# A change to a kernel

A Trainium2 kernel in raw Bass. Each change is traced through the code before it is run; then its result is given, and at the end why.

## The inputs

The reference program's inputs, by name, type and shape:

~~~text
x: float32 [2, 1024, 256]
cond_256: float32 [2, 64]
mask_SxS_bk1: bool [1024, 1024]
L0_cond_rms_w: float32 [256]
L0_cond_wg_W: float32 [256, 8]
L0_cond_wg_b: float32 [8]
L0_cond_gg_W: float32 [64, 8]
L0_cond_gg_b: float32 [8]
L0_cond_W1: float32 [8, 256, 512]
L0_cond_b1: float32 [8, 512]
L0_cond_W2: float32 [8, 512, 512]
L0_cond_b2: float32 [8, 512]
L0_cond_W3: float32 [8, 512, 256]
L0_cond_b3: float32 [8, 256]
L0_attn_Wqkv: float32 [256, 768]
L0_attn_bqkv: float32 [768]
L0_attn_Wg: float32 [256, 682]
L0_attn_bg: float32 [682]
L0_attn_Wu: float32 [256, 682]
L0_attn_bu: float32 [682]
L0_attn_Wd: float32 [682, 256]
L0_attn_bd: float32 [256]
L0_attn_g1: float32 [256]
L0_attn_b1: float32 [256]
L0_attn_g2: float32 [256]
L0_attn_b2: float32 [256]
L0_cond2_Wq: float32 [256, 256]
L0_cond2_Wk: float32 [256, 256]
L0_cond2_Wv: float32 [256, 256]
L0_cond2_Wo: float32 [256, 256]
L0_cond2_rms_scale: float32 [256]
L0_cond2_Wc: float32 [512, 64]
L0_cond2_bc: float32 [512]
L0_ffn_gate_w: float32 [16, 256]
L0_ffn_w_gate: float32 [16, 256, 128]
L0_ffn_w_up: float32 [16, 256, 128]
L0_ffn_w_down: float32 [16, 128, 256]
L0_ffn_sw_gate: float32 [256, 128]
L0_ffn_sw_up: float32 [256, 128]
L0_ffn_sw_down: float32 [128, 256]
~~~

## The kernel

This version passes the check below. Parts that the changes do not touch are left out, as marked.

~~~python
from contextlib import ExitStack
import concourse.bass as bass
from concourse import mybir
ALU = mybir.AluOpType
ACT = mybir.ActivationFunctionType
F32 = mybir.dt.float32
F32R = mybir.dt.float32r
BF16 = mybir.dt.bfloat16
I32 = mybir.dt.int32
U32 = mybir.dt.uint32
U8 = mybir.dt.uint8
# ... lines 12 to 17 stand in the diff
    def __init__(self, eng, sem):
        self.eng, self.sem, self.base, self.k = eng, sem, 0, 0
    def on(self, eng):
        self.eng = eng
        return self
    def link(self, ins):
        self.k += 1
        ins.then_inc(self.sem, 1)
        self.eng.wait_ge(self.sem, self.base + self.k)
def adaln_block(nc, d, out):
    T, D = d["x"].shape
    B = d["cond"].shape[0]
    S = T // B
    C = d["cond"].shape[1]
    NT, KC, G = T // P, D // P, T // GT
    TG = GT // P
    NB = NT // B
    E1, _, M1 = d["W1"].shape
    MC = M1 // P
# ... lines 37 to 39 left out
    E2, _, H2 = d["w_gate"].shape
    HD = 16
    NH = D // HD
    HC = NH // KC
    VW = HD + 2
    LW = D + 2
    QT = S // P
    with ExitStack() as ctx:
        def sem(name):
            return ctx.enter_context(nc.semaphore(name))
        def sb(name, shape, dt=F32):
            return ctx.enter_context(nc.sbuf_tensor(name, shape, dt))
        ps = [ctx.enter_context(nc.psum_tensor(f"bank{i}", [P, GT], F32)) for i in range(8)]
        ident = sb("ident", [P, P])
        act_hi = sb("act_hi", [P, KC, T], F32R)
# ... lines 55 to 61 stand in the diff
        x_tok = d["x"].rearrange("(i p) d -> p i d", p=P)
        def transpose_stage(src):
            n0 = turns_done[0]
            turns_done[0] += KC * G
            with nc.Block() as block:
                @block.tensor
                def _(pe):
# ... lines 69 to 77 left out
                def _(act):
                    for u in range(KC * G):
                        k, g = u % KC, u // KC
                        act.wait_ge(turned, n0 + u + 1)
                        act.activation(act_hi[:, k, g * GT:(g + 1) * GT], ps[u % 4][:, :],
                                       ACT.Copy).then_inc(hi_done, 1)
                @block.vector
                def _(dve):
                    for u in range(KC * G):
                        k, g = u % KC, u // KC
                        sl = slice(g * GT, (g + 1) * GT)
                        dve.wait_ge(hi_done, n0 + u + 1)
                        dve.tensor_tensor(act_lo[:, k, sl], ps[u % 4][:, :], act_hi[:, k, sl],
                                          ALU.subtract).then_inc(lo_done, 1)
        def norm_rows(chain, act_req, act_ack, n_done, var_ap, tmp, eps, scale=1.0):
            chain.link(chain.eng.tensor_scalar(tmp, var_ap, scale, eps, ALU.mult, ALU.add))
            chain.eng.tensor_copy(tmp, tmp).then_inc(act_req, 1)
            chain.eng.wait_ge(act_ack, n_done)
            chain.link(chain.eng.reciprocal(tmp, tmp))
        def stage_gate1():
            loaded, tok_in, w_in = [sem(f"g1_xT{g}") for g in range(G)], sem("g1_x"), sem("g1_w")
# ... lines 99 to 104 stand in the diff
                    return st.enter_context(nc.sbuf_tensor(name, shape, dt))
                xT = sbl("g1_xTraw", [P, KC, T])
                xk = sbl("g1_xtok", [P, NT, D])
                junk = sbl("g1_junk", [P, D])
                wg = sbl("g1_wg", [P, KC, E1])
                rw = sbl("g1_rw", [P, KC])
                wgh, wgl = sbl("g1_wgh", [P, KC, E1], F32R), sbl("g1_wgl", [P, KC, E1], F32R)
                bia, bib = sbl("g1_ba", [P, E1]), sbl("g1_bb", [P, E1])
                gg = sbl("g1_gg", [C, E1])
                cT, cTb = sbl("g1_cT", [C, B]), sbl("g1_cTb", [C, B, P])
                ss, r = sbl("g1_ss", [P, NT]), sbl("g1_r", [P, NT])
# ... lines 116 to 123 stand in the diff
                    for g in range(G):
                        sp.dma_start(xT[:, :, g * GT:(g + 1) * GT],
                                     d["xT"].rearrange("(k p) t -> p k t", p=P)[:, :, g * GT:(g + 1) * GT]).then_inc(loaded[g], 16)
                    sp.dma_start(wg[:, :, :], d["wg_W"].rearrange("(k p) e -> p k e", p=P)).then_inc(w_in, 16)
                    sp.dma_start(rw[:, :], d["rms_w_cols"]).then_inc(w_in, 16)
                    sp.dma_start(bia[:, :], d["wg_b"].partition_broadcast(P)).then_inc(w_in, 16)
# ... lines 130 to 135 stand in the diff
                    pool.wait_ge(idn, 1)
                    pool.affine_select(out=ident[:, :], in_=ident[:, :], compare_op=ALU.not_equal, fill=1.0,
# ... lines 138 to 143 stand in the diff
                    act.wait_ge(tok_in, 16)
                    for i in range(NT):
                        if i:
                            act.wait_ge(sq, i)
                        act.activation(junk[:, :], xk[:, i, :], ACT.Square,
                                       accum_out=ss[:, i:i + 1]).then_inc(sq, 1)
                    act.wait_ge(root_in, 1)
# ... lines 151 to 154 left out
                def _(dve):
# ... lines 156 to 160 left out
                    dve.tensor_tensor(wgl[:, :, :], wg[:, :, :], wgh[:, :, :], ALU.subtract).then_inc(wready, 1)
                    dve.tensor_copy(cTb[:, :, :], cT[:, :].unsqueeze(2).to_broadcast([C, B, P])).then_inc(wready, 1)
# ... lines 163 to 181 left out
                    dve.tensor_tensor(z[:, :, :], z[:, :, :], mx[:, :].unsqueeze(2).to_broadcast([P, NT, E1]),
                                      ALU.subtract).then_inc(ein, 1)
                    dve.wait_ge(eout, 1)
                    ch.link(dve.tensor_reduce(sm[:, :], w8[:, :, :], AX.X, ALU.add))
                    ch.link(dve.reciprocal(sm[:, :], sm[:, :]))
                    ch.link(dve.tensor_tensor(w8[:, :, :], w8[:, :, :],
                                              sm[:, :].unsqueeze(2).to_broadcast([P, NT, E1]), ALU.mult))
                    for i in range(NT):
                        last = dve.max(top[:, i, :], w8[:, i, :])
                    ch.link(last)
                    for i in range(NT):
                        last = dve.max_index(idx[:, i, :], top[:, i, :], w8[:, i, :])
# ... lines 194 to 206 stand in the diff
                    for b in range(B):
                        last = pe.matmul(ps[1][:, b * E1:(b + 1) * E1], cTb[:, b, :], gg[:, :], start=True, stop=True)
                    last.then_inc(cbias, 1)
                    w2 = (wgh, wgl)
                    for i in range(NT):
                        if i % TG == 0:
                            pe.wait_ge(asplit, i // TG + 1)
                        for n, (k, (a, b)) in enumerate((k, p) for k in range(KC) for p in PASSES):
# ... lines 215 to 388 stand in the diff
                dve.tensor_tensor(lo, raw, hi, ALU.subtract).then_inc(done, 1)
        def stage_linear_attention():
            kvh = [ctx.enter_context(nc.sbuf_tensor(f"la_kv{h}", [P, B, KC, LW], F32R)) for h in "hl"]
            w_in, wsp = sem("la_win"), sem("la_wsplit")
            qps, qu, qm, qe = sem("la_qps"), sem("la_qu"), sem("la_qm"), sem("la_qe")
            kps, kt, ke, ks = sem("la_kps"), sem("la_kt"), sem("la_ke"), sem("la_ks")
            kvps, kvs, ones = sem("la_kvps"), sem("la_kvs"), sem("la_ones")
            with ExitStack() as st:
                def sbl(name, shape, dt=F32):
                    return st.enter_context(nc.sbuf_tensor(name, shape, dt))
# ... lines 399 to 407 left out
                def _(sp):
                    sp.dma_start(raw[:, :, :], d["Wqkv"].rearrange("(k p) n -> p k n", p=P)).then_inc(w_in, 16)
                    sp.dma_start(bq[:, :], d["bq_cols"]).then_inc(w_in, 16)
                    sp.dma_start(bkv[:, :], d["bqkv"][D:3 * D].partition_broadcast(P)).then_inc(w_in, 16)
                @block.tensor
                def _(pe):
# ... lines 414 to 430 left out
                    for i in range(NT):
# ... lines 432 to 434 left out
                        b0, first, fin = i // NB, i % NB == 0, i % NB == NB - 1
# ... lines 436 to 444 left out
                def _(act):
                    act.wait_ge(w_in, 48)
                    for n in range(NQ):
# ... lines 448 to 450 left out
                        act.activation(qu_sb[:, n % 2, :], ps[n % 2][:, :], ACT.Identity,
                                       bias=bq[:, n % KC:n % KC + 1]).then_inc(qu, 1)
# ... lines 453 to 466 left out
                def _(dve):
# ... lines 468 to 497 left out
                    for b in range(B):
                        dve.wait_ge(kvps, (b + 1) * NB)
                        for c in range(KC):
                            bank = ps[4 + 2 * (b % 2) + c][:, 0:LW]
# ... lines 502 to 504 left out
        def layer_norm(ch, dve, act_sems, src, stats, mv, rstd, gb, n_done, eps=1e-5):
# ... lines 506 to 520 left out
        def stage_linear_out(kvh):
            nps, nuse = sem("lo_ps"), sem("lo_used")
            req, ack, gin = sem("lo_req"), sem("lo_ack"), sem("lo_gin")
            with ExitStack() as st:
                def sbl(name, shape, dt=F32):
                    return st.enter_context(nc.sbuf_tensor(name, shape, dt))
# ... lines 527 to 531 left out
                def _(sp):
                    for n, name in enumerate(("g1", "be1")):
                        sp.dma_start(gb[:, n, :], d[name].partition_broadcast(P)).then_inc(gin, 16)
# ... lines 535 to 544 left out
                def _(act):
                    act.wait_ge(req, 1)
                    act.activation(rstd[:, :], rstd[:, :], ACT.Sqrt).then_inc(ack, 1)
# ... lines 548 to 559 left out
        def stage_feed_forward():
            w_in, wsp = sem("ff_win"), sem("ff_wsplit")
# ... lines 562 to 565 left out
            with ExitStack() as st:
                def sbl(name, shape, dt=F32):
                    return st.enter_context(nc.sbuf_tensor(name, shape, dt))
# ... lines 569 to 699 left out
                def _(sp):
                    for g in range(G):
                        sp.dma_start(xk[:, g * TG:(g + 1) * TG, :], x_tok[:, g * TG:(g + 1) * TG, :]).then_inc(xin[g], 16)
                @block.vector
                def _(dve):
                    for g in range(G):
                        sl = slice(g * TG, (g + 1) * TG)
                        dve.wait_ge(xin[g], 16)
                        dve.tensor_tensor(y[:, sl, :], y[:, sl, :], xk[:, sl, :], ALU.add).then_inc(radd, 1)
# ... lines 709 to 713 left out
                def sbl(name, shape, dt=F32):
                    return st.enter_context(nc.sbuf_tensor(name, shape, dt))
# ... lines 716 to 726 left out
                def _(sp):
                    for n, name in enumerate(("WqT", "WkT", "WvT")):
                        sp.dma_start(raw[:, n, :, :], d[name].rearrange("(k p) n -> p k n", p=P)).then_inc(w_in, 16)
                    sp.dma_start(m32[:, :, :], d["mask"].rearrange("(q p) t -> p q t", p=P)).then_inc(m_in, 16)
                @block.gpsimd
                def _(pool):
                    pool.memset(one[:, :], 1.0).then_inc(cset, 1)
                    pool.iota(rank[:, :], pattern=[[1, QT]], base=0, channel_multiplier=0,
                              allow_small_or_imprecise_dtypes=True).then_inc(cset, 1)
# ... lines 736 to 814 left out
        def stage_attention(kT, v_tok, n_live, live_at, mbias, pen, identb):
            names = ("dve", "built", "sps", "sub", "pex", "ptps", "ptev", "pvps", "pvuse", "alpha", "alex", "init", "used")
            dch, built, sps, sub, pex, ptps, ptev, pvps, pvuse, alpha, alex, init, used = (sem(f"at_{x}") for x in names)
            with ExitStack() as st:
                def sbl(name, shape, dt=F32):
                    return st.enter_context(nc.sbuf_tensor(name, shape, dt))
# ... lines 821 to 833 left out
                NSTEP = QT * KC
# ... lines 835 to 988 left out
                def sbl(name, shape, dt=F32):
                    return st.enter_context(nc.sbuf_tensor(name, shape, dt))
# ... lines 991 to 1000 left out
                def _(sp):
                    sp.dma_start(raw[:, :, :], d["WoT"].rearrange("(k p) n -> p k n", p=P)).then_inc(w_in, 16)
                    sp.dma_start(wc[:, :], d["WcT"]).then_inc(cin, 16)
                    sp.dma_start(cT[:, :], d["condT"]).then_inc(cin, 16)
                    sp.dma_start(bc[:, :], d["bc"].partition_broadcast(P)).then_inc(cin, 16)
                    sp.dma_start(rs[:, :], d["rms_scale"].partition_broadcast(P)).then_inc(cin, 16)
# ... lines 1007 to 1059 left out
                def sbl(name, shape, dt=F32):
                    return st.enter_context(nc.sbuf_tensor(name, shape, dt))
# ... lines 1062 to 1069 left out
                def _(sp):
                    sp.dma_start(gw[:, :], d["gate_w"]).then_inc(gin, 16)
# ... lines 1072 to 1129 left out
        def stage_experts2(comb):
            names = ("wsp", "dve", "hps", "sil", "h32", "hhi", "hsp", "ops", "used", "out")
            win = [sem(f"e2_win{n}") for n in range(2)]
            wsp, dch, hps, sil, h32d, hhi, hsp, ops, used, stored = (sem(f"e2_{x}") for x in names)
            LAG = 2
            NE = E2 + 1
            NW = 2 * KC * H2 + D
# ... lines 1137 to 1139 left out
            with ExitStack() as st:
                def sbl(name, shape, dt=F32):
                    return st.enter_context(nc.sbuf_tensor(name, shape, dt))
# ... lines 1143 to 1148 left out
                def _(sp):
                    def load(e, slot):
                        for name, o, c, n in (("w_gate", 0, KC, H2), ("w_up", OU, KC, H2), ("w_down", OD, 1, D)):
                            src = d[name].rearrange("e (c p) n -> p e c n", p=P)[:, bass.ds(e, 1), :, :]
                            sp.dma_start(raw[:, slot, o:o + c * n].rearrange("p (a c n) -> p a c n", a=1, c=c),
                                         src).then_inc(win[slot], 16)
# ... lines 1155 to 1170 left out
                def _(pe):
                    def up(s, step, e):
                        par, g = (s // G) % 2, s % G
# ... lines 1174 to 1182 left out
                    def down(s, step):
                        par = (s // G) % 2
# ... lines 1185 to 1212 left out
                def _(act):
                    act.nop().then_inc(sil, 2)
                    def body(s, step, *_):
                        if s is None:
                            return
                        act.wait_ge(hps, 2 * step + 1)
                        act.wait_ge(h32d, step + 1)
                        act.activation(sl_sb[:, s % 2, :], ps[s % 2][:, :], ACT.Silu).then_inc(sil, 1)
                    hidden_steps(act, body)
                @block.gpsimd
                def _(pool):
                    def body(s, step, *_):
                        if s is None:
                            return
                        pool.wait_ge(hhi, step + 1)
                        pool.tensor_tensor(hh[1][:, s % HS, :], h32[:, s % 2, :], hh[0][:, s % HS, :],
                                           ALU.subtract).then_inc(hsp, 1)
                    hidden_steps(pool, body)
                @block.vector
                def _(dve):
# ... lines 1233 to 1241 left out
                    def body(s, step, out_s, t, last_turn):
                        if s is not None:
                            dve.wait_ge(sil, step + 3)
                            dve.wait_ge(hps, 2 * step + 2)
                            if out_s is not None:
                                dve.wait_ge(hsp, step - 1)
                            dve.tensor_tensor(h32[:, s % 2, :], ps[2 + s % 2][:, :], sl_sb[:, s % 2, :],
                                              ALU.mult).then_inc(h32d, 1)
                            dve.wait_ge(h32d, step + 3)
                            dve.tensor_copy(hh[0][:, s % HS, :], h32[:, s % 2, :]).then_inc(hhi, 1)
                        if out_s is not None:
                            g = out_s % G
                            first = (step - LAG) * TG
                            for j in range(TG):
                                i = g * TG + j
                                dve.wait_ge(ops, first + j + 1)
                                dve.wait_ge(used, first + 1)
                                dve.scalar_tensor_tensor(out=y[:, i, :], in0=ps[4 + j][:, 0:D],
                                                         scalar=comb[:, i, bass.ds(2 * t + out_s // G, 1)],
                                                         in1=y[:, i, :], op0=ALU.mult, op1=ALU.add).then_inc(used, 1)
                            if g == G - 1 and s is not None:
                                par = out_s // G
                                if not (last_turn and par):
                                    chains[par].base, chains[par].k = t + 1, 0
                                    split(par, t + 2, chains[par])
# ... lines 1267 to 1272 stand in the diff
        stage_linear_out(kvh)
        transpose_stage(y)
        stage_feed_forward()
        stage_residual()
        transpose_stage(y)
        v_tok = sb("v_tok", [P, NT, D])
        with ExitStack() as st:
            def sbm(name, shape, dt=F32):
                return st.enter_context(nc.sbuf_tensor(name, shape, dt))
# ... lines 1282 to 1331 left out
~~~

## The check

Each version is built for the chip and then run in the instruction-level simulator with its race detector on. The run must end, and the outputs must be finite and agree with the reference within bounds. A version can fail by a data race, a semaphore race, a deadlock, NaN or inf, wrong values, a read of memory that it has not written, or a refusal by the build. The simulator fills memory that was never written with NaN and refuses most reads of bytes that still belong to an earlier tile.

## Change 1, to the kernel above

~~~diff
--- before.py
+++ after.py
@@ -12,6 +12,7 @@
 AX = mybir.AxisListType
 P = 128
 GT = 512
+ET = 256
 PASSES = ((0, 0), (0, 1), (1, 0))
 MASKED = -1e30
 class Chain:
@@ -55,7 +56,13 @@
         act_lo = sb("act_lo", [P, KC, T], F32R)
         actT = (act_hi, act_lo)
         y = sb("y", [P, NT, D])
-        cw = sb("cw", [P, NT, E1])
+        TILES = 2 * T // ET + 2 * (E1 - 2) + 2
+        LONG = (TILES + T // ET) * ET
+        x_rows = nc.dram_tensor("x_rows", [LONG, D], F32, kind="Internal").ap()
+        y_rows = nc.dram_tensor("y_rows", [LONG, D], F32, kind="Internal").ap()
+        top2 = sb("top2", [P, NT, 8])
+        place = sb("place", [P, NT, 2], U32)
+        tiles = sb("tiles", [P, 3, E1], I32)
         dve_chain = Chain(None, sem("dve_chain"))
         turned, hi_done, lo_done = sem("tr_turned"), sem("tr_hi"), sem("tr_lo")
         turns_done = [0]
@@ -99,6 +106,8 @@
             idn = sem("g1_ident")
             wready, asplit = sem("g1_wready"), sem("g1_split")
             sq, logit, cbias = sem("g1_sq"), sem("g1_logit"), sem("g1_cbias")
+            filled, selected, ranked, placed, scattered = (sem(f"g1_{x}") for x in (
+                "filled", "selected", "ranked", "placed", "scattered"))
             root_in, root, ein, eout = sem("g1_rootin"), sem("g1_root"), sem("g1_ein"), sem("g1_eout")
             with ExitStack() as st:
                 def sbl(name, shape, dt=F32):
@@ -116,8 +125,17 @@
                 bb = sbl("g1_bias", [P, B, E1])
                 z, w8 = sbl("g1_z", [P, NT, E1]), sbl("g1_w8", [P, NT, E1])
                 mx, sm = sbl("g1_mx", [P, NT]), sbl("g1_sm", [P, NT])
-                top, idx, idf = sbl("g1_top", [P, NT, 8]), sbl("g1_idx", [P, NT, 8], U32), sbl("g1_idf", [P, NT, 8])
-                io, oh = sbl("g1_iota", [P, E1]), sbl("g1_oh", [P, NT, E1])
+                top = top2
+                idx, idf = sbl("g1_idx", [P, NT, 8], U32), sbl("g1_idf", [P, NT, 8])
+                io = sbl("g1_iota", [P, E1])
+                oh = [sbl(f"g1_oh{n}", [P, NT, E1]) for n in range(2)]
+                sel, pos = sbl("g1_sel", [P, NT, E1]), sbl("g1_pos", [P, NT, E1])
+                selsum, cnt = sbl("g1_selsum", [P, E1]), sbl("g1_cnt", [P, E1])
+                thr, tri8 = sbl("g1_thr", [P, T // ET]), sbl("g1_tri8", [P, E1, E1])
+                cmp_, nt, bt = sbl("g1_cmp", [P, E1, T // ET]), sbl("g1_nt", [P, E1]), sbl("g1_bt", [P, E1])
+                pf = sbl("g1_pf", [P, NT, 2])
+                ones, tri = sbl("g1_ones", [P, P]), sbl("g1_tri", [P, P])
+                zero = sbl("g1_zero", [P, D])
                 block = st.enter_context(nc.Block())
                 @block.sync
                 def _(sp):
@@ -130,6 +148,12 @@
                     sp.dma_start(bib[:, :], d["gg_b"].partition_broadcast(P)).then_inc(w_in, 16)
                     sp.dma_start(gg[:, :], d["gg_W"]).then_inc(w_in, 16)
                     sp.dma_start(cT[:, :], d["condT"]).then_inc(w_in, 16)
+                    sp.wait_ge(idn, 8)
+                    rows = x_rows[0:TILES * ET, :].rearrange("(p n) d -> p n d", p=P)
+                    part = TILES * ET // P // 4
+                    for n in range(4):
+                        sp.dma_start(rows[:, n * part:(n + 1) * part, :],
+                                     zero[:, :].unsqueeze(1).to_broadcast([P, part, D])).then_inc(filled, 16)
                 @block.gpsimd
                 def _(pool):
                     pool.memset(ident[:, :], 0.0).then_inc(idn, 1)
@@ -138,6 +162,26 @@
                                        base=0, pattern=[[-1, P]], channel_multiplier=1).then_inc(idn, 1)
                     pool.iota(io[:, :], pattern=[[1, E1]], base=0, channel_multiplier=0,
                               allow_small_or_imprecise_dtypes=True).then_inc(idn, 1)
+                    pool.iota(thr[:, :], pattern=[[ET, T // ET]], base=0, channel_multiplier=0,
+                              allow_small_or_imprecise_dtypes=True).then_inc(idn, 1)
+                    pool.memset(ones[:, :], 1.0).then_inc(idn, 1)
+                    pool.memset(tri[:, :], 1.0).then_inc(idn, 1)
+                    pool.memset(tri8[:, :, :], 1.0).then_inc(idn, 1)
+                    pool.memset(zero[:, :], 0.0).then_inc(idn, 1)
+                    pool.wait_ge(idn, 8)
+                    pool.affine_select(out=tri[:, :], in_=tri[:, :], compare_op=ALU.is_gt, fill=0.0,
+                                       base=0, pattern=[[1, P]], channel_multiplier=-1).then_inc(idn, 1)
+                    pool.affine_select(out=tri8[:, :, :], in_=tri8[:, :, :], compare_op=ALU.is_gt, fill=0.0,
+                                       base=0, pattern=[[1, E1], [-1, E1]], channel_multiplier=0).then_inc(idn, 1)
+                    pool.wait_ge(filled, 16 * 4)
+                    pool.wait_ge(placed, 1)
+                    pool.wait_ge(tok_in, 16)
+                    for i in range(NT):
+                        for n in range(2):
+                            pool.indirect_dma_start(
+                                out=x_rows, out_offset=bass.IndirectOffsetOnAxis(ap=place[:, i, n:n + 1], axis=0),
+                                in_=xk[:, i, :], in_offset=None).then_inc(scattered, 16)
+                    pool.wait_ge(scattered, 16 * 2 * NT)
                 @block.scalar
                 def _(act):
                     act.dma_start(xk[:, :, :], x_tok).then_inc(tok_in, 16)
@@ -194,13 +238,34 @@
                     ch.link(last)
                     ch.link(dve.tensor_copy(idf[:, :, :], idx[:, :, :]))
                     dve.wait_ge(idn, 3)
+                    dve.wait_ge(idn, 10)
                     for n in range(2):
-                        ch.link(dve.tensor_tensor(oh[:, :, :], io[:, :].unsqueeze(1).to_broadcast([P, NT, E1]),
+                        ch.link(dve.tensor_tensor(oh[n][:, :, :], io[:, :].unsqueeze(1).to_broadcast([P, NT, E1]),
                                                   idf[:, :, n:n + 1].to_broadcast([P, NT, E1]), ALU.is_equal))
-                        dst = cw if n == 0 else oh
-                        ch.link(dve.tensor_tensor(dst[:, :, :], oh[:, :, :],
-                                                  top[:, :, n:n + 1].to_broadcast([P, NT, E1]), ALU.mult))
-                    ch.link(dve.tensor_tensor(cw[:, :, :], cw[:, :, :], oh[:, :, :], ALU.add))
+                    ch.link(dve.tensor_tensor(sel[:, :, :], oh[0][:, :, :], oh[1][:, :, :], ALU.add))
+                    dve.tensor_reduce(selsum[:, :], sel[:, :, :].rearrange("p i e -> p e i"), AX.X,
+                                      ALU.add).then_inc(selected, 1)
+                    dve.wait_ge(ranked, 1)
+                    ch.link(dve.tensor_copy(cnt[:, :], ps[2][:, NT * E1:(NT + 1) * E1]))
+                    ch.link(dve.tensor_tensor(cmp_[:, :, :], cnt[:, :].unsqueeze(2).to_broadcast([P, E1, T // ET]),
+                                              thr[:, :].unsqueeze(1).to_broadcast([P, E1, T // ET]), ALU.is_gt))
+                    ch.link(dve.tensor_reduce(nt[:, :], cmp_[:, :, :], AX.X, ALU.add))
+                    ch.link(dve.tensor_scalar(nt[:, :], nt[:, :], 2.0, None, ALU.max))
+                    ch.link(dve.tensor_tensor(tri8[:, :, :], tri8[:, :, :],
+                                              nt[:, :].unsqueeze(1).to_broadcast([P, E1, E1]), ALU.mult))
+                    ch.link(dve.tensor_reduce(bt[:, :], tri8[:, :, :], AX.X, ALU.add))
+                    ch.link(dve.tensor_copy(tiles[:, 0, :], nt[:, :]))
+                    ch.link(dve.tensor_copy(tiles[:, 1, :], bt[:, :]))
+                    ch.link(dve.tensor_reduce(sm[:, 0:1], nt[:, :], AX.X, ALU.add))
+                    ch.link(dve.tensor_scalar(tiles[:, 2, 0:1], sm[:, 0:1], -1.0, float(LONG // ET - 1),
+                                              ALU.mult, ALU.add))
+                    ch.link(dve.tensor_scalar(bt[:, :], bt[:, :], float(ET), float(ET), ALU.mult, ALU.add))
+                    ch.link(dve.tensor_tensor(pos[:, :, :], ps[2][:, 0:NT * E1].rearrange("p (i e) -> p i e", i=NT),
+                                              bt[:, :].unsqueeze(1).to_broadcast([P, NT, E1]), ALU.add))
+                    for n in range(2):
+                        ch.link(dve.tensor_tensor(oh[n][:, :, :], oh[n][:, :, :], pos[:, :, :], ALU.mult))
+                        ch.link(dve.tensor_reduce(pf[:, :, n], oh[n][:, :, :], AX.X, ALU.add))
+                    dve.tensor_copy(place[:, :, :], pf[:, :, :]).then_inc(placed, 1)
                 @block.tensor
                 def _(pe):
                     pe.wait_ge(wready, 2)
@@ -215,174 +280,256 @@
                             last = pe.matmul(ps[0][:, i * E1:(i + 1) * E1], actT[a][:, k, i * P:(i + 1) * P],
                                              w2[b][:, k, :], start=n == 0, stop=n == 3 * KC - 1)
                     last.then_inc(logit, 1)
+                    pe.wait_ge(selected, 1)
+                    pe.matmul(ps[2][:, 0:NT * E1], tri[:, :], sel[:, :, :].rearrange("p i e -> p (i e)"),
+                              start=True, stop=False)
+                    for k in range(1, NT):
+                        pe.matmul(ps[2][:, k * E1:NT * E1], ones[:, :],
+                                  sel[:, 0:NT - k, :].rearrange("p i e -> p (i e)"), start=False, stop=k == NT - 1)
+                    pe.matmul(ps[2][:, NT * E1:(NT + 1) * E1], ones[:, :], selsum[:, :],
+                              start=False, stop=True, skip_group_check=True).then_inc(ranked, 1)
         def stage_experts1():
-            b3_in, b_in = sem("e1_b3in"), sem("e1_bin")
-            win, wsp, dch = [sem(f"e1_win{n}") for n in range(3)], sem("e1_wsplit"), sem("e1_dve")
+            win, wsp = [sem(f"e1_win{n}") for n in range(3)], sem("e1_wsplit")
+            wch = sem("e1_dve")
+            xin, xturned, xhi, xsp = sem("e1_xin"), sem("e1_xturned"), sem("e1_xhi"), sem("e1_xsplit")
             h_ps, evac, h_hi, h_s = sem("e1_hps"), sem("e1_evac"), sem("e1_hhi"), sem("e1_hsplit")
-            o_ps, o_used, cwt, b3d = sem("e1_ops"), sem("e1_oused"), sem("e1_cwt"), sem("e1_b3")
+            o_ps, o_add, stored, zeroed = sem("e1_ops"), sem("e1_oadd"), sem("e1_stored"), sem("e1_zeroed")
+            unused = sem("e1_unused")
             O2, O3 = KC * M1, KC * M1 + MC * M1
             NW = O3 + MC * D
             PARTS = ((0, O2, KC), (O2, O3, MC), (O3, NW, MC))
             CH = 2 * MC
-            NS = 2 * G
-            NT0 = NT + 0
+            CP = CH // 2
+            TT = ET // P
+            assert TT * D == GT and 2 * ET == GT and KC * ET == GT
             with ExitStack() as st:
                 def sbl(name, shape, dt=F32):
                     return st.enter_context(nc.sbuf_tensor(name, shape, dt))
                 raw = sbl("e1_raw", [P, NW])
                 w = [[sbl(f"e1_w{p}{h}", [P, NW], F32R) for h in "hl"] for p in range(2)]
-                h1 = [sbl(f"e1_h1{h}", [P, MC, GT], F32R) for h in "hl"]
-                h2 = [sbl(f"e1_h2{h}", [P, MC, GT], F32R) for h in "hl"]
-                u = sbl("e1_u", [P, 4, GT])
+                h1 = [sbl(f"e1_h1{h}", [P, MC, ET], F32R) for h in "hl"]
+                h2 = [sbl(f"e1_h2{h}", [P, MC, ET], F32R) for h in "hl"]
+                u = sbl("e1_u", [P, CP, 2, ET])
+                xg, xs = sbl("e1_xg", [P, TT, D]), [sbl(f"e1_xs{h}", [P, KC, ET], F32R) for h in "hl"]
+                yo, nobody = sbl("e1_yo", [P, TT, D]), sbl("e1_nobody", [P, TT, D])
                 rawb, bias = sbl("e1_rawb", [P, 2, MC]), sbl("e1_bias", [P, 2, 2, MC])
-                b3s, cwT = sbl("e1_b3s", [E1, D]), sbl("e1_cwT", [E1, T])
+                rawb3, bias3 = sbl("e1_rawb3", [P, D]), sbl("e1_bias3", [P, 2, D])
                 block = st.enter_context(nc.Block())
-                def turns(eng, body):
+                def experts(eng, between, step):
+                    def turn(t, last):
+                        for par in range(2):
+                            e = bass.ds(2 * t + par, 1)
+                            count = eng.value_load(tiles[0:1, 0, e], min_val=2, max_val=T // ET)
+                            first = eng.value_load(tiles[0:1, 1, e], min_val=0, max_val=TILES - 3)
+                            step(first, par, 1 - par, (t, par, last))
+                            between(t, par, last)
+                            with eng.Fori(1, count) as i:
+                                step(first + i, par, par, None)
                     with eng.Fori(0, E1 // 2 - 1) as t:
-                        body(t, False)
-                    body(E1 // 2 - 1, True)
+                        turn(t, False)
+                    turn(E1 // 2 - 1, True)
+                    count = eng.value_load(tiles[0:1, 0, E1 - 1:E1], min_val=2, max_val=T // ET)
+                    first = eng.value_load(tiles[0:1, 1, E1 - 1:E1], min_val=0, max_val=TILES - 3)
+                    return first + count
+                rows = lambda v, n: v.rearrange("(n j p) d -> p n j d", p=P, j=TT)[:, bass.ds(n, 1), :, :]
+                tile4 = lambda v: v[:, :, :].unsqueeze(1)
                 @block.sync
                 def _(sp):
-                    sp.dma_start(b3s[:, :], d["b3"]).then_inc(b3_in, 16)
-                    def load(e, wait):
+                    def load_weights(e):
                         for n, (name, (o, o_end, c)) in enumerate(zip(("W1", "W2", "W3"), PARTS)):
-                            if wait:
-                                sp.wait_ge(wsp, 3 * e + n - 2)
                             src = d[name].rearrange("e (c p) n -> p e c n", p=P)[:, bass.ds(e, 1), :, :]
                             sp.dma_start(raw[:, o:o_end].rearrange("p (a c n) -> p a c n", a=1, c=c),
                                          src).then_inc(win[n], 16)
                             if n == 0:
                                 for m in range(2):
                                     sp.dma_start(rawb[:, m:m + 1, :],
-                                                 d[f"b{m + 1}_cols"][:, bass.ds(e, 1), :]).then_inc(b_in, 16)
-                    load(0, False)
-                    with sp.Fori(1, E1) as e:
-                        load(e, True)
+                                                 d[f"b{m + 1}_cols"][:, bass.ds(e, 1), :]).then_inc(win[n], 16)
+                            if n == 2:
+                                sp.dma_start(rawb3[:, :], d["b3"].rearrange("e d -> (e d)")[bass.ds(e * D, D)]
+                                             .partition_broadcast(P)).then_inc(win[n], 16)
+                    def load_rows(n):
+                        sp.dma_start(tile4(xg), rows(x_rows, n)).then_inc(xin, 16)
+                    def store_rows(n):
+                        sp.wait_ge(o_add, n + 2)
+                        sp.dma_start(rows(y_rows, n), tile4(yo)).then_inc(stored, 16)
+                    def step(n, par, par3, _):
+                        sp.wait_ge(xturned, n + 1)
+                        load_rows(n + 2)
+                        store_rows(n)
+                    def between(t, par, last):
+                        if last:
+                            return
+                        e = 2 * t + par
+                        sp.wait_ge(wsp, 3 * (e + 2))
+                        load_weights(e + 2)
+                    load_weights(0)
+                    load_rows(1)
+                    sp.wait_ge(wsp, 3)
+                    load_weights(1)
+                    n = experts(sp, between, step)
+                    store_rows(n)
                 @block.tensor
                 def _(pe):
-                    for g in range(G):
-                        for j in range(TG):
-                            last = pe.transpose(ps[4 + g][0:E1, j * P:(j + 1) * P], cw[:, g * TG + j, :], ident[:, :])
-                        last.then_inc(cwt, 1)
-                    pe.wait_ge(o_used, G)
-                    pe.wait_ge(b3_in, 16)
-                    for i in range(NT):
-                        if i >= 4:
-                            pe.wait_ge(evac, i - 3)
-                        pe.matmul(ps[i % 4][:, 0:D], cwT[:, i * P:(i + 1) * P], b3s[:, :],
-                                  start=True, stop=True).then_inc(b3d, 1)
-                    def hidden(wt, o, kc, src, tok, number, deps):
+                    def turn_rows(n):
+                        pe.wait_ge(xin, (n + 1) * 16)
+                        for k in range(KC):
+                            for j in range(TT):
+                                last = pe.transpose(ps[5][:, k * ET + j * P:k * ET + (j + 1) * P],
+                                                    xg[:, j, k * P:(k + 1) * P], ident[:, :])
+                        last.then_inc(xturned, 1)
+                    def hidden(wt, o, kc, src, n, half):
                         for m in range(MC):
-                            pe.wait_ge(evac, NT + number + m - 3)
+                            c = half * MC + m
+                            if m % 2 == 0:
+                                pe.wait_ge(evac, n * CH + c + 2)
+                            bank = ps[c // 2][:, (c % 2) * ET:(c % 2 + 1) * ET]
                             for k in range(kc):
-                                if deps is not None and m == 0:
-                                    pe.wait_ge(h_s, 4 + deps + k + 1)
-                                for n, (a, b) in enumerate(PASSES):
-                                    last = pe.matmul(ps[m % 4][:, :],
-                                                     wt[a][:, o + k * M1 + m * P:o + k * M1 + (m + 1) * P],
-                                                     src[b][:, k, tok], start=k + n == 0,
-                                                     stop=k == kc - 1 and n == 2)
+                                if half and m == 0 and k % 2 == 0:
+                                    pe.wait_ge(h_s, (n + 1) * CP + k // 2 + 1)
+                                for i, (a, b) in enumerate(PASSES):
+                                    last = pe.matmul(bank, wt[a][:, o + k * M1 + m * P:o + k * M1 + (m + 1) * P],
+                                                     src[b][:, k, :], start=k + i == 0, stop=k == kc - 1 and i == 2)
                             last.then_inc(h_ps, 1)
-                    def layer3(wt, number, tiles):
-                        pe.wait_ge(h_s, 4 + number + MC)
-                        for j in range(TG):
-                            pe.wait_ge(o_used, tiles + j + 1)
-                            for n, (k, (a, b)) in enumerate((k, p) for k in range(MC) for p in PASSES):
-                                last = pe.matmul(ps[4 + j][:, 0:D], h2[a][:, k, j * P:(j + 1) * P],
+                    def layer3(wt, n):
+                        pe.wait_ge(h_s, (n + 1) * CP)
+                        pe.wait_ge(o_add, n + 1)
+                        for j in range(TT):
+                            for i, (k, (a, b)) in enumerate((k, p) for k in range(MC) for p in PASSES):
+                                last = pe.matmul(ps[4][:, j * D:(j + 1) * D], h2[a][:, k, j * P:(j + 1) * P],
                                                  wt[b][:, O3 + k * D:O3 + (k + 1) * D],
-                                                 start=n == 0, stop=n == 3 * MC - 1)
-                            last.then_inc(o_ps, 1)
-                    def body(t, _):
-                        for s in range(NS):
-                            par, g = s // G, s % G
-                            number = (t * NS + s) * CH
-                            if g == 0:
-                                pe.wait_ge(wsp, (2 * t + par + 1) * 3)
-                            hidden(w[par], 0, KC, actT, slice(g * GT, (g + 1) * GT), number, None)
-                            if s:
-                                layer3(w[(s - 1) // G], number - MC, (t * NS + s - 1) * TG)
-                            hidden(w[par], O2, MC, h1, slice(0, GT), number + MC, number)
-                        layer3(w[1], (t + 1) * NS * CH - MC, ((t + 1) * NS - 1) * TG)
-                    turns(pe, body)
+                                                 start=i == 0, stop=i == 3 * MC - 1)
+                        last.then_inc(o_ps, 1)
+                    def step(n, par, par3, at):
+                        if at is not None:
+                            pe.wait_ge(wsp, (2 * at[0] + at[1] + 1) * 3)
+                        pe.wait_ge(xsp, n + 1)
+                        hidden(w[par], 0, KC, xs, n, 0)
+                        layer3(w[par3], n)
+                        turn_rows(n + 1)
+                        hidden(w[par], O2, MC, h1, n, 1)
+                    turn_rows(0)
+                    pe.wait_ge(zeroed, 5)
+                    n = experts(pe, lambda *_: None, step)
+                    layer3(w[1], n)
                 @block.scalar
                 def _(act):
-                    for i in range(NT):
-                        act.wait_ge(b3d, i + 1)
-                        act.activation(y[:, i, :], ps[i % 4][:, 0:D], ACT.Copy).then_inc(evac, 1)
-                    def body(t, _):
-                        for s in range(NS):
-                            par = s // G
-                            if s % G == 0:
-                                act.wait_ge(wsp, (2 * t + par + 1) * 3)
-                            for c in range(CH):
-                                number = (t * NS + s) * CH + c
-                                act.wait_ge(h_ps, number + 1)
-                                act.wait_ge(h_s, number + 1)
-                                act.activation(u[:, c % 4, :], ps[c % 4][:, :], ACT.Relu,
-                                               bias=bias[:, par, c // MC, c % MC:c % MC + 1])\
-                                   .then_inc(evac, 1)
-                    turns(act, body)
+                    act.nop().then_inc(evac, CH)
+                    def rows_hi(n):
+                        act.wait_ge(xturned, n + 1)
+                        act.activation(xs[0][:, :, :], ps[5][:, :].rearrange("p (k t) -> p k t", k=KC),
+                                       ACT.Copy).then_inc(xhi, 1)
+                    def step(n, par, par3, at):
+                        if at is not None:
+                            act.wait_ge(wsp, (2 * at[0] + at[1] + 1) * 3)
+                        for c in range(CH):
+                            if c == MC:
+                                rows_hi(n + 1)
+                            if c % 2 == 0:
+                                act.wait_ge(h_ps, n * CH + c + 2)
+                                act.wait_ge(h_s, n * CP + c // 2 + 1)
+                            act.activation(u[:, c // 2, c % 2, :], ps[c // 2][:, (c % 2) * ET:(c % 2 + 1) * ET],
+                                           ACT.Relu, bias=bias[:, par, c // MC, c % MC:c % MC + 1]).then_inc(evac, 1)
+                    rows_hi(0)
+                    experts(act, lambda *_: None, step)
                 @block.gpsimd
                 def _(pool):
-                    for c in range(4):
-                        pool.memset(u[:, c, :], 0.0).then_inc(h_s, 1)
-                    def body(t, _):
-                        for s in range(NS):
-                            for c in range(CH):
-                                number = (t * NS + s) * CH + c
-                                h = (h1, h2)[c // MC]
-                                pool.wait_ge(h_hi, number + 1)
-                                pool.tensor_tensor(h[1][:, c % MC, :], u[:, c % 4, :], h[0][:, c % MC, :],
-                                                   ALU.subtract).then_inc(h_s, 1)
-                    turns(pool, body)
+                    for v in (h2[0][:, :, :], h2[1][:, :, :], w[1][0][:, O3:NW], w[1][1][:, O3:NW]):
+                        pool.memset(v.bitcast(F32), 0.0).then_inc(zeroed, 1)
+                    pool.memset(bias3[:, 1, :], 0.0).then_inc(zeroed, 1)
+                    pool.nop().then_inc(h_s, CP)
+                    pool.memset(nobody[:, :, :], 0.0).then_inc(zeroed, 1)
+                    pool.wait_ge(zeroed, 6)
+                    count = pool.value_load(tiles[0:1, 0, E1 - 1:E1], min_val=2, max_val=T // ET)
+                    first = pool.value_load(tiles[0:1, 1, E1 - 1:E1], min_val=0, max_val=TILES - 3)
+                    with pool.Fori(first + count + 1, LONG // ET) as n:
+                        pool.dma_start(rows(y_rows, n), tile4(nobody)).then_inc(unused, 16)
+                    def step(n, par, par3, _):
+                        for c in range(CP):
+                            h = (h1, h2)[c // (CP // 2)]
+                            k = 2 * (c % (CP // 2))
+                            pool.wait_ge(h_hi, n * CP + c + 1)
+                            pool.tensor_tensor(h[1][:, k:k + 2, :], u[:, c, :, :], h[0][:, k:k + 2, :],
+                                               ALU.subtract).then_inc(h_s, 1)
+                    n = experts(pool, lambda *_: None, step)
+                    left = pool.value_load(tiles[0:1, 2, 0:1], min_val=1, max_val=LONG // ET)
+                    pool.wait_ge(unused, left * 16)
+                    pool.wait_ge(stored, n * 16 + 32)
                 @block.vector
                 def _(dve):
-                    ch = Chain(dve, dch)
-                    for g in range(G):
-                        dve.wait_ge(cwt, g + 1)
-                        dve.tensor_copy(cwT[:, g * GT:(g + 1) * GT], ps[4 + g][0:E1, :]).then_inc(o_used, 1)
+                    ch = Chain(dve, wch)
+                    dve.nop().then_inc(o_add, 1)
+                    dve.nop().then_inc(stored, 16)
                     def split_weights(par, e, n):
                         o, o_end, _ = PARTS[n]
-                        dve.wait_ge(win[n], 16 * (e + 1))
+                        dve.wait_ge(win[n], (e + 1) * (48, 16, 32)[n])
                         if n == 0:
-                            dve.wait_ge(b_in, 32 * (e + 1))
                             ch.link(dve.tensor_copy(bias[:, par, :, :], rawb[:, :, :]))
+                        if n == 2:
+                            ch.link(dve.tensor_copy(bias3[:, par, :], rawb3[:, :]))
                         ch.link(dve.tensor_copy(w[par][0][:, o:o_end], raw[:, o:o_end]))
                         dve.tensor_tensor(w[par][1][:, o:o_end], raw[:, o:o_end], w[par][0][:, o:o_end],
                                           ALU.subtract).then_inc(wsp, 1)
+                    def rows_lo(n):
+                        dve.wait_ge(xhi, n + 1)
+                        dve.tensor_tensor(xs[1][:, :, :], ps[5][:, :].rearrange("p (k t) -> p k t", k=KC),
+                                          xs[0][:, :, :], ALU.subtract).then_inc(xsp, 1)
+                    def hi(n, c):
+                        h = (h1, h2)[c // (CP // 2)]
+                        k = 2 * (c % (CP // 2))
+                        dve.wait_ge(evac, (n + 1) * CH + 2 * c + 2)
+                        dve.tensor_copy(h[0][:, k:k + 2, :], u[:, c, :, :]).then_inc(h_hi, 1)
+                    def output(n, par3):
+                        dve.wait_ge(o_ps, n + 1)
+                        dve.wait_ge(stored, (n + 1) * 16)
+                        dve.tensor_tensor(yo[:, :, :], ps[4][:, :].rearrange("p (j d) -> p j d", j=TT),
+                                          bias3[:, par3, :].unsqueeze(1).to_broadcast([P, TT, D]),
+                                          ALU.add).then_inc(o_add, 1)
+                    def step(n, par, par3, at):
+                        def next_weights(part):
+                            if at is not None and not (at[2] and at[1]):
+                                if part == 0:
+                                    ch.base, ch.k = before + (2 * at[0] + at[1]) * 5, 0
+                                split_weights(1 - par, 2 * at[0] + at[1] + 1, part)
+                        for c in range(CP // 2):
+                            hi(n, c)
+                        next_weights(0)
+                        output(n, par3)
+                        rows_lo(n + 1)
+                        next_weights(1)
+                        for c in range(CP // 2, CP):
+                            hi(n, c)
+                        next_weights(2)
                     for n in range(3):
                         split_weights(0, 0, n)
                     before = ch.k
-                    def hi(number, c):
-                        h = (h1, h2)[c // MC]
-                        dve.wait_ge(evac, NT + number + c + 1)
-                        dve.tensor_copy(h[0][:, c % MC, :], u[:, c % 4, :]).then_inc(h_hi, 1)
-                    def add_tiles(t, s):
-                        g = s % G
-                        tiles = (t * NS + s) * TG
-                        dve.wait_ge(o_used, tiles + TG)
-                        for j in range(TG):
-                            i = g * TG + j
-                            dve.wait_ge(o_ps, tiles + j + 1)
-                            dve.scalar_tensor_tensor(out=y[:, i, :], in0=ps[4 + j][:, 0:D],
-                                                     scalar=cw[:, i, bass.ds(2 * t + s // G, 1)],
-                                                     in1=y[:, i, :], op0=ALU.mult, op1=ALU.add)\
-                               .then_inc(o_used, 1)
-                    def body(t, last):
-                        ch.base, ch.k = before + t * 2 * 4, 0
-                        for s in range(NS):
-                            par, g = s // G, s % G
-                            number = (t * NS + s) * CH
-                            if g and not (last and par):
-                                split_weights(1 - par, 2 * t + par + 1, g - 1)
-                            for c in range(MC):
-                                hi(number, c)
-                            if s:
-                                add_tiles(t, s - 1)
-                            for c in range(MC, CH):
-                                hi(number, c)
-                        add_tiles(t, NS - 1)
-                    turns(dve, body)
+                    rows_lo(0)
+                    dve.wait_ge(zeroed, 5)
+                    n = experts(dve, lambda *_: None, step)
+                    output(n, 1)
+        def stage_combine():
+            gathered, added = [sem(f"co_in{g}") for g in range(G)], sem("co_add")
+            with ExitStack() as st:
+                two = st.enter_context(nc.sbuf_tensor("co_two", [P, NT, 2, D], F32))
+                block = st.enter_context(nc.Block())
+                @block.gpsimd
+                def _(pool):
+                    for i in range(NT):
+                        for n in range(2):
+                            pool.indirect_dma_start(
+                                out=two[:, i, n, :], out_offset=None, in_=y_rows,
+                                in_offset=bass.IndirectOffsetOnAxis(ap=place[:, i, n:n + 1], axis=0))\
+                                .then_inc(gathered[i // TG], 16)
+                @block.vector
+                def _(dve):
+                    for g in range(G):
+                        dve.wait_ge(gathered[g], 16 * 2 * TG)
+                        for i in range(g * TG, (g + 1) * TG):
+                            dve.tensor_scalar(y[:, i, :], two[:, i, 0, :], top2[:, i, 0:1], None,
+                                              ALU.mult).then_inc(added, 1)
+                        dve.wait_ge(added, (g + 1) * TG)
+                        for i in range(g * TG, (g + 1) * TG):
+                            dve.scalar_tensor_tensor(out=y[:, i, :], in0=two[:, i, 1, :], scalar=top2[:, i, 1:2],
+                                                     in1=y[:, i, :], op0=ALU.mult, op1=ALU.add)
         def weights_split(dve, ch, pairs, done):
             for raw, hi, lo in pairs:
                 ch.link(dve.tensor_copy(hi, raw))
@@ -1267,6 +1414,7 @@
                     hidden_steps(dve, body)
         stage_gate1()
         stage_experts1()
+        stage_combine()
         qp = [sb(f"qp{h}", [P, KC, T], F32R) for h in "hl"]
         transpose_stage(y)
         kvh = stage_linear_attention()
~~~

### Trace

**Step 1. Hunks in order.**
- `ET = 256` is added.
- `cw` goes. `x_rows`, `y_rows` (DRAM, `LONG` rows), `top2`, `place` and `tiles` arrive.
- Gate 1 gains five semaphores, new SBUF tensors, a zero fill, new pool constants, a scatter, a rank computation on `ps[2]`, and its PE matmuls.
- `stage_experts1` is rewritten: 256-row tiles, runtime loops, `ps[0..3]` for hidden layers, `ps[4]` for outputs, `ps[5]` for transposes.
- `stage_combine` gathers two rows per token into `y` and is called after the experts.

**Step 2. Sizes.** The asserts give D=256, KC=2, TT=2. The old code's `ps[4 + g]` bounds G by 4, and hidden banks below `ps[4]` bound CP by 4. Take T=2048, NT=16, E1=8, MC=4, CH=8, CP=4. Then TILES=16+12+2=30 and LONG/ET=38. Tiles per expert are `max(2, ceil(cnt/256))`. Two experts of 2048 rows and six empty ones give N=28; three nonempty experts give under 16+10+3. So N is at most 28. The last prefetch is tile (N-1)+2=29, inside the 30 filled tiles.

**Step 3. Gate 1 constants.** `idn` rises ident 1, 2, io 3, thr 4, ones 5, tri 6, tri8 7, zero 8. Pool then waits for 8 before the two selects (9, 10). SP's `sp.wait_ge(idn, 8)` therefore sees all memsets done, and no ninth increment can substitute. DVE waits for 10 before using `tri8` and `thr`. Are `tri` and `ones` ready for PE? PE waits `selected`, which DVE raises after 10. Ordered.

**Step 4. Ranks.** `tri[k,m]` is 1 where m-k>0, so `tri.T @ sel` counts earlier partitions. For k=1..15 the `ones` matmul adds `sel[0:NT-k]` into columns `k*E1` onward, so tile i receives tiles 0..i-1. Does the count column, `start=False`, add to stale data? The Trainium skill's PSUM page says `first_mm` clears the written bits over the whole bank on every quadrant written. The first matmul has `start=True` on 128 partitions, so columns 128..135 have clear bits and are overwritten. The bank holds 136 of 512 columns. DVE reads after `ranked`, carried by the last matmul, and PE completes in order. How the group check treats the narrowing regions is not printed; the flags themselves are sound.

**Step 5. Places.** `tri8[a,b]` is 1 for b<a; times `nt[b]` and reduced, it yields the base tile. `bt*256+256` starts expert rows at tile 1. `tiles[:,2,0]` is 37-N. Each dependent DVE operation is linked; the PSUM operand is single in each `tensor_tensor`. `bt` is altered only after its copy into `tiles` is linked. `place` is finished at `placed`.

**Step 6. Scatter.** Could the zero fill overwrite scattered rows? Pool waits `filled` 64 (four DMAs), then `placed`, then `tok_in`. Places are unique, since ranks are exclusive within an expert and a token's two experts differ. Pool ends with `scattered` at 512, all 32 DMAs. The fill covers 7680 rows as 60 per partition, four parts of 15.

**Step 7. Row pipeline.** Tile 1 is loaded first; PE's `turn_rows(0)` waits `xin` 16. At n=0 SP waits `xturned` 1, then loads tile 2 over `xg`, which the transposes have finished reading. `turn_rows(1)` waits 32. `ps[5]` is rewritten only after `xsp` n+1, when ACT and DVE have both read it. `xs[0]` is rewritten after `xturned` n+2, behind `hidden(n,0)` in PE order.

**Step 8. Hidden banks.** `evac` starts at 8. At n=0, c=0 PE waits 2; at n=1, c=6 it waits 16, which is eight real evacuations. A bank holds columns c and c+1; ACT waits `h_ps` n*8+c+2 at each even c, so both halves are finished before it reads. `start=True` on the second half clears bits only after the first half has accumulated. Is `u` reused early? ACT waits `h_s` n*4+c//2+1, the nop's 4 included, so pool's previous read is complete.

**Step 9. Layer 3 and outputs.** `layer3(n)` uses the preceding step's `h2`. It waits `h_s` (n+1)*4 and `o_add` n+1. DVE's second-half `hi(n, c)` writes `h2` only after `output(n)` has waited `o_ps` n+1, so the WAR is ordered; pool's low half follows `h_hi`. At n=0 the operands are `h2`, `w[1]` O3..NW and `bias3[:,1]`. Who wrote them? Pool's first five memsets; PE and DVE both wait `zeroed` 5, and the `nobody` memset comes later on the same queue. `bitcast(F32)` on F32R storage is an open builder point, though zeros need no rounding.

**Step 10. Weights.** In expert e's first step DVE splits e+1 into `w[1-par]`. Part 0 follows `evac` of step n, so the former expert's first-layer reads and bias reads are over. Part 2 and `bias3[1-par]` follow `output(n, 1-par)`. The links per expert are 2+1+2=5, matching `before + (2*at[0] + at[1]) * 5`. `win` steps are 48, 16, 32, matching three, one and two DMAs. SP loads e+2 after `wsp` 3*(e+2); the last e is 5, loading expert 7.

**Step 11. Deadlock trial.** SP's `store_rows(n)` awaits DVE's output, which needs `win[0]` of e+1. Those loads were issued in `between` of e-1, or before the loops for e=0. DVE's `rows_lo(n+1)` needs PE's `turn_rows(n+1)`, fed by the load SP issues before that store. ACT's `rows_hi(n+1)` precedes its second half, and PE's `turn_rows(n+1)` precedes `hidden` half 1. No cycle. At the end PE runs `layer3(w[1],N)`, DVE `output(N)`, SP `store_rows(N)`.

**Step 12. DRAM completion.** SP stores tiles 0..N. Pool writes N+1..37, that is 37-N DMAs, equal to `left`. `stored` ends at 16+16(N+1)=16N+32, exactly pool's last wait. A gather therefore reads only landed data, all of it written.

**Step 13. Combine.** Each `gathered[g]` waits 16*2*4=128, the full count of its eight DMAs. The product is complete by `added` (g+1)*4 before the fused add reads `y`. Space: `two` takes 32 KiB and the expert weights 80 KiB, far from the limit. No printed line still uses `cw`; lines left out cannot be checked.

**Step 14. Weighing.** No certain or possible fault was found in the printed lines. The riskiest access is the gather from `y_rows`, closed by `pool.wait_ge(stored, n * 16 + 32)` together with the `unused` wait. Residual doubt lies in the group check's view of the partial-region accumulation and the builder's view of the bitcast memset. The forecast is a pass.

Verdict before the run: it passes the check (chance of passing: 77 in 100).

### Result

The version passed the check.

## Why change 1 passed

A near version failed with a data race:

~~~text
PsumBankConflict: PSUM bank conflict (core 0): Activation READ(bank0) and the earlier PE WRITE(bank0) both use PSUM bank 0, partitions 0-31, and nothing orders them: the earlier instruction is PE instruction #131 and engine Activation is only synchronized with PE instructions through #125.
Prior Instruction I-935 :  PE Matmult out=[dt.float32@bank0_set+256:[[512, 128], [1, 256]]] in=[dt.float32r@e1_xsh_set+256:[[512, 128], [1, 256]], dt.float32r@e1_w0l_set+640:[[4096, 128], [1, 128]]] start_tensor_calc=False stop_tensor_calc=True tile_size=(128, 128) tile_position=(0, 0)  update:S[e1_hps]++1
[cut]
~~~

From that version to this one (the hunks that bear on the fault; 8 others are left out):

~~~diff
--- before.py
+++ after.py
@@ -424,6 +425,6 @@
                             if c == MC:
                                 rows_hi(n + 1)
-                            act.wait_ge(h_ps, n * CH + c + 1)
                             if c % 2 == 0:
+                                act.wait_ge(h_ps, n * CH + c + 2)
                                 act.wait_ge(h_s, n * CP + c // 2 + 1)
                             act.activation(u[:, c // 2, c % 2, :], ps[c // 2][:, (c % 2) * ET:(c % 2 + 1) * ET],
~~~

The near version broke at the packing of two hidden columns into one PSUM bank: `bank = ps[c // 2][:, (c % 2) * ET:(c % 2 + 1) * ET]`. ACT must not read columns 0 to 255 while PE still fills 256 to 511. The passing code keeps this with `act.wait_ge(h_ps, n * CH + c + 2)` at each even c.

The near version waited `n * CH + c + 1`, so at n=0, c=0 one finished column sufficed. Its message names the pair. PE #131 writes `bank0_set+256` with weight offset 640 = 512 + 128, that is k=1, m=1, and carries the `e1_hps` increment: the last matmul of column c=1. ACT was synchronized only through #125, and one column is KC × 3 = 6 matmuls, so #125 ends column 0. Waiting for 2 covers #131.

The rule is in the message and in the Trainium skill's PSUM page: two engines on the same bank and quadrant collide even at disjoint columns. In the other direction, PE's `evac` wait of `n * CH + c + 2` holds back the next refill until both halves are evacuated.

On a chip. No chip run of this version is shown, and a pass in the simulator leaves that open.

The trace in hindsight. The forecast was right. Step 8 decided it: "ACT waits `h_ps` n*8+c+2 at each even c, so both halves are finished before it reads" closes exactly the pair that the near version's message names, although Step 14 ranked the `y_rows` gather as riskier. Step 2 took T=2048 from the bank bounds, not from a printed shape; the message's strides do agree with KC=2 and a row of 4096 weights. Step 13 says that left-out lines could still use `cw`. The pass settles Step 14's two doubts, the narrowing accumulation regions and the bitcast memset, for the build and simulator only.

To carry over. When a change packs two matmul outputs into one PSUM bank, check that the first reader of either half waits for the last matmul into both halves, and that the next writer waits for both reads.
